# A change to a kernel

A Trainium2 kernel in raw Bass. Each change is traced through the code before it is run; then its result is given, and at the end why.

## The inputs

From the reference program:

~~~python
kernel_name = 'mk_early_fusion_d1_tok_img1024_r4_e52a6f'
~~~

The reference program's inputs, by name, type and shape:

~~~text
x: float32 [32, 3, 64, 64]
txt: float32 [32, 128, 256]
L0_tok_W: float32 [256, 768]
L0_tok_b: float32 [256]
L0_tok_pos_emb: float32 [16, 256]
L0_attn_time_decay: float32 [256]
L0_attn_time_first: float32 [256]
L0_attn_time_mix: float32 [256]
L0_attn_Wk: float32 [256, 256]
L0_attn_Wv: float32 [256, 256]
L0_attn_Wr: float32 [256, 256]
L0_attn_Wo: float32 [256, 256]
L0_ffn_w_gate: float32 [768, 256]
L0_ffn_w_up: float32 [768, 256]
L0_ffn_w_down: float32 [256, 768]
~~~

## The kernel

This version passes the check below. Parts that the changes do not touch are left out, as marked.

~~~python
from contextlib import ExitStack
import concourse.bass as bass
from concourse import mybir
ALU = mybir.AluOpType
ACT = mybir.ActivationFunctionType
F32 = mybir.dt.float32
I16 = mybir.dt.int16
U16 = mybir.dt.uint16
I32 = mybir.dt.int32
F16 = mybir.dt.float16
AX = mybir.AxisListType
ABSMAX = bass.bass_isa.ReduceOp.max
P = 128
C = 256
CH = C // P
B = 32
NTXT = 128
NIMG = 16
T = NTXT + NIMG
TP = T + 1
PS = 16
CIN = 3
IMG = 64
PX = IMG // PS
KT = CIN * PS * PS // P
HID = 768
M = HID // P
BLK = 32
SEQS = 2
W = CH * SEQS * TP
HW = SEQS * TP
CT = SEQS * NTXT
NCH = B // SEQS
ICH = B * NIMG // CT
NALL = NCH + ICH
# ... lines 36 to 42 stand in the diff
QMAX = 32767.0
WMAX = 7.0
TINY = 1e-12
SIGQ = 65536.0
EXPONENT = 0x7F800000
HEAD = 2.0 ** -11
def fused_block(nc, x, txt, tok_w, tok_b, pos, tdecay, tfirst, tmix, wk, wv, wr, wo, wg, wu, wd, out):
    ctx = ExitStack()
    with ctx:
        def sb(name, shape, dt=F32):
            return ctx.enter_context(nc.sbuf_tensor(name, shape, dt))
        def sem(name):
            return ctx.enter_context(nc.semaphore(name))
        h2_dram = nc.dram_tensor("h2_scratch", [NALL, P, 2 * C], F32).ap()
        XQ = sb("XQ", [P, NALL * 2 * C])
        WT = sb("WT", [P, 3 * CH * HID])
        BIG = sb("BIG", [P, M * TOK])
        WORK = sb("WORK", [P, 10240])
        used = {"BIG": 0, "WORK": 0}
        def cut(where, size):
            region = BIG if where == "BIG" else WORK
            at = used[where]
            used[where] = at + size
            return region[:, at:at + size]
        decay_row = cut("BIG", W)
        parts = [WT[:, k * HID:(k + 1) * HID].bitcast(F16) for k in range(6)]
        wgT = [w.rearrange("p (h o) -> p h o", h=CH) for w in parts[0:2]]
        wuT = [w.rearrange("p (h o) -> p h o", h=CH) for w in parts[2:4]]
        wdT = [w.rearrange("p (m o) -> p m o", m=M) for w in parts[4:6]]
        gate = BIG[:, :].rearrange("p (m t) -> p m t", m=M)
# ... lines 73 to 98 left out
        assert used["BIG"] <= M * TOK and used["WORK"] <= 10240, used
        def h2_of(i, p):
            return xn[1] if isinstance(i, int) and i == NALL - 1 else h2[p]
        def x2_of(i, p):
            return xn[0] if isinstance(i, int) and i == NALL - 1 else x2[p]
        xint = xn[0].bitcast(I16)
        U = 3 * FT // 2
        gq = [WORK[:, k * U:(k + 1) * U].bitcast(I16).rearrange("p (m t) -> p m t", m=3) for k in range(2)]
        sq = [WORK[:, (2 + k) * U:(3 + k) * U].bitcast(U16).rearrange("p (m t) -> p m t", m=3) for k in range(2)]
        sg = [WORK[:, (4 + 2 * k) * U:(6 + 2 * k) * U].rearrange("p (m t) -> p m t", m=3) for k in range(2)]
        up_kept = WORK[:, 8 * U:8 * U + M * FT].rearrange("p (m t) -> p m t", m=M)
        g2q, uq = gq, [s.bitcast(I16) for s in sq]
        OU = M * CT // 2
        oq = [WORK[:, k * OU:(k + 1) * OU].bitcast(I16).rearrange("p (m t) -> p m t", m=M) for k in range(2)]
        res = [WORK[:, 2 * OU + k * 2 * C:2 * OU + (k + 1) * 2 * C] for k in range(2)]
        op = [[XQ[:, (2 * k + n) * OU:(2 * k + n + 1) * OU].bitcast(F16).rearrange("p (m t) -> p m t", m=M)
               for n in range(2)] for k in range(2)]
        h2r = [XQ[:, 4 * OU + k * 2 * C:4 * OU + (k + 1) * 2 * C] for k in range(2)]
        ident = sb("ident", [P, P])
        sel = sb("sel", [PX + 1, P])
        chan = sb("chan", [P, 3, CH])
        decay = sb("decay", [P, CH])
        dec1 = sb("dec1", [P, CH])
        first = sb("first", [P, CH])
        omt = sb("omt", [P, CH])
        epsc = sb("epsc", [P, 1])
# ... lines 125 to 130 stand in the diff
        nm = [sb(f"nm{k}", [P, 4]) for k in range(3)]
        mn = [sb(f"mn{k}", [P, 4]) for k in range(3)]
        ve = [sb(f"ve{k}", [P, 4]) for k in range(3)]
        xmax = sb("xmax", [P, NALL])
        gmax = sb("gmax", [P, 4, NU])
        amax = sb("amax", [P, 8])
        tot = sb("tot", [P, 8])
        sc = sb("sc", [P, 16])
        bmax = sb("bmax", [P, 3, M * C // BLK])
        brec = sb("brec", [P, 3, M * C // BLK])
        wloc = sb("wloc", [P, 4])
        wtot = sb("wtot", [P, 4])
        wpow = sb("wpow", [P, 4])
        wunit = sb("wunit", [P, 4])
        wfac = sb("wfac", [P, 4])
        PSUM = ctx.enter_context(nc.psum_tensor("PSUM", [P, 8, 512], F32))
        KB, VB, RB, TEXT_T, TEXT_O = PSUM[:, 0:2, 0:SEQS * T], PSUM[:, 2:4, 0:SEQS * T], PSUM[:, 4:6, 0:SEQS * T], 6, 7
        def t_bank(i):
            return 2 + i - NCH if isinstance(i, int) and i >= NCH else TEXT_T
        def o_bank(i):
            return i - NCH if isinstance(i, int) and i >= NCH else TEXT_O
        S = {}
        for name in """ident wtok_in attn_in ffn_in0 ffn_in1 ffn_in2 ximg_in0 ximg_in1 ximg_in2 x_patch sel chan_in pos_in txt_in0 txt_in1
            decay_e decay_n decay_first omt_ready epsc_ready zeroed
            prep_t prep_e prep_hi prep_lo wloc wtot wdeq
            tok_psum img_h img_st img_mv img_ve img_rs img_nm img_xn img_t img_e img_re
            st1 mv1 ve rs nm xn1 t1 xp_txt xp_img am_ready ax_ready xm_ready k_psum v_psum r_psum
            exp_k tanh_r ke_min kv_ready pn pd fk wkv z_ready u_ready den num rec rw rimg
            o_psum h2_ready st2 mv2 x2_ready t2 xq_ready x2_max h2_out0 h2_out1
            loc tot scal chain xi xh xl g_psum g_sb g_max gq_ready sg_ready sq_ready g2_ready g2_max
            u_psum u_max u_kept d_psum uq_ready g2q_ready o_ready o_max
            oq_ready oh_ready ol_ready y_psum res_ready h2_in0 h2_in1 out0 out1 out_img""".split():
            S[name] = sem(name)
        block = ctx.enter_context(nc.Block())
        def loop(eng, count, body):
# ... lines 166 to 176 stand in the diff
        def col(name, n=1):
            k = SCALARS.index(name)
            return sc[:, k:k + n]
        def later(j):
            return not (isinstance(j, int) and j == 0)
        def prep_jobs():
            jobs = []
            r = raw_tok.rearrange("p (h i) -> p h i", h=CH)
            for f in range(0, KT, 2):
                srcs = [r[:, h, (f + d) * P:(f + d + 1) * P] for d in range(2) for h in range(CH)]
                jobs.append((srcs, wtokT[:, f:f + 2, :], "wtok_in", 16))
            r = x_patch.rearrange("p (x f) -> p x f", x=PX)
            for f in range(KT):
                srcs = [r[:, g, f * P:(f + 1) * P] for g in range(PX)]
                jobs.append((srcs, xT[:, f, :], "x_patch", f // 2 + 1))
            for n in range(4):
                r = raw_attn[n].rearrange("p (h i) -> p h i", h=CH)
                srcs = [r[:, oh, ih * P:(ih + 1) * P] for ih in range(CH) for oh in range(CH)]
                jobs.append((srcs, projT[n], "attn_in", 64))
            for n, dst in ((0, wgT), (1, wuT)):
                r = raw_ffn[n].rearrange("p (m i) -> p m i", m=M)
                for m in range(0, M, 2):
                    srcs = [r[:, m + d, ih * P:(ih + 1) * P] for ih in range(CH) for d in range(2)]
                    jobs.append((srcs, [w[:, :, m * P:(m + 2) * P] for w in dst], "wdeq", n + 1))
            r = raw_ffn[2].rearrange("p (h i) -> p h i", h=CH)
            for m in range(0, M, 2):
# ... lines 203 to 209 left out
        NATTJ = NTOKJ + 4
        NLATE = NATTJ + M // 2
        def prep_bank(n):
            return n % 4 if n < NLATE else (6, 7, 0, 1, 2, 3)[n - NLATE]
        def bank_view(n):
            return PSUM[:, prep_bank(n), :].rearrange("p (a b) -> p a b", a=2)
        @block.sync
        def _(sp):
# ... lines 218 to 228 left out
            def load_txt(j):
                for p in range(2):
                    if later(j):
                        sp.wait_ge(S[f"txt_in{p}"], 16 * j)
                    sp.dma_start(XQ[:, bass.ds((2 * j + p) * 2 * C, 2 * C)].rearrange("p (s c) -> p s c", s=SEQS),
                                 tv[bass.ds(2 * j + p, 1)].rearrange("n t s c -> (n t) s c")).then_inc(S[f"txt_in{p}"], 16)
            load_txt(0)
            for n, (wsrc, parts) in enumerate(((wg, M), (wu, M), (wd, CH))):
                sp.dma_start(raw_ffn[n].rearrange("p (m f) -> p m f", m=parts),
                             wsrc.rearrange("(m p) f -> p m f", p=P)).then_inc(S[f"ffn_in{n}"], 16)
            with sp.Fori(1, NCH // 2) as j:
                load_txt(j)
            with sp.Fori(0, NALL // 2 - 1) as j:
                for p in range(2):
                    sp.wait_ge(S["h2_ready"], 2 * j + p + 1)
                    sp.dma_start(h2_dram[bass.ds(2 * j + p, 1)].rearrange("n p c -> (n p) c"),
                                 h2[p]).then_inc(S[f"h2_out{p}"], 16)
            for i in range(NALL - 2, NALL):
                sp.wait_ge(S["h2_ready"], i + 1)
                sp.dma_start(h2_dram[i], h2_of(i, i % 2)).then_inc(S[f"h2_out{i % 2}"], 16)
            for p in range(2):
                sp.wait_ge(S[f"h2_out{p}"], 16 * (NALL // 2))
            sp.wait_ge(S["d_psum"], M * (NF - 1))
# ... lines 252 to 254 left out
            with sp.Fori(0, NCH // 2) as j:
                for p in range(2):
                    sp.wait_ge(S["res_ready"], 2 * j + p + 1)
                    sp.dma_start(ov[bass.ds(2 * j + p, 1), NIMG:T].rearrange("n t s c -> (n t) s c"),
                                 res[p].rearrange("p (s c) -> p s c", s=SEQS)).then_inc(S[f"out{p}"], 16)
                    sp.dma_start(h2r[p], h2_dram[bass.ds(2 * j + 2 + p, 1)].rearrange("n p c -> (n p) c")
# ... lines 261 to 270 left out
        def _(pool):
# ... lines 272 to 281 left out
            nc.gpsimd.memset(epsc[:], K_EPS).then_inc(S["zeroed"], 1)
# ... lines 283 to 287 left out
            def norm_rows(k, a, b, names, i):
# ... lines 289 to 292 left out
                nc.gpsimd.tensor_scalar(mn[k][:, a:b], mv[k][:, a:b, 0], -1.0, None, ALU.mult).then_inc(s_ve, 1)
                pool.wait_ge(s_ve, 2 * i + 2)
                pool.wait_ge(s_rs, i + 1)
                nc.gpsimd.tensor_tensor(nm[k][:, a:b], mn[k][:, a:b], rs[k][:, a:b], ALU.mult).then_inc(s_nm, 1)
            def norm(e, p, s1=True, s4=True):
                if s1:
                    pool.wait_ge(S["mv1"], e + 1)
                    if not (isinstance(e, int) and e < 2):
                        pool.wait_ge(S["xn1"], SEQS * (e - 1))
                if s4:
                    pool.wait_ge(S["mv2"], e - 3)
                    if not (isinstance(e, int) and e < 6):
                        pool.wait_ge(S["x2_ready"], SEQS * (e - 5))
                norm_rows(p, 0 if s1 else SEQS, 2 * SEQS if s4 else SEQS, ("ve", "rs", "nm"), e)
            def img_columns(i, p):
                if not (isinstance(i, int) and i < 2):
                    pool.wait_ge(S["xm_ready"], i - 1)
                nc.gpsimd.tensor_copy(
                    xp[p].rearrange("p (h s t) -> p h s t", h=CH, t=TP)[:, :, :, 1:1 + NIMG],
                    ximgT[:, :, bass.ds(SEQS * i, SEQS), :]).then_inc(S["xp_img"], 1)
# ... lines 313 to 321 left out
            def numerator(i, p):
# ... lines 323 to 326 left out
                nc.gpsimd.tensor_tensor(Pn[p][:, 0:W - 1], Pn[p][:, 0:W - 1], u[p][:, 1:W], ALU.mult).then_inc(S["num"], 1)
            def keep_img(i, p):
                pool.wait_ge(S["rw"], i + 1)
                nc.gpsimd.tensor_copy(rimgT[:, :, bass.ds(SEQS * i, SEQS), :],
# ... lines 331 to 362 left out
            with pool.Fori(2, NCH // 2 - 2) as j:
# ... lines 364 to 370 left out
            for k in range(NCH - 1, NALL):
# ... lines 372 to 381 left out
        def _(pe):
            pe.wait_ge(S["ident"], 2)
            def prep(a, b):
                for n in range(a, b):
                    srcs, dst, src_sem, val = JOBS[n]
                    pe.wait_ge(S[src_sem], val)
                    before = n - 4
                    if before >= NATTJ:
                        pe.wait_ge(S["prep_lo"], before - NATTJ + 1)
                    elif before >= 0:
                        pe.wait_ge(S["prep_e"], before + 1)
                    for k, s in enumerate(srcs):
                        last = nc.tensor.transpose(PSUM[:, prep_bank(n), k * P:(k + 1) * P], s, ident[:])
                    last.then_inc(S["prep_t"], 1)
            def tok(f):
                pe.wait_ge(S["prep_e"], NTOKW + f + 1)
                for g in range(PX):
                    nc.tensor.matmul(PSUM[:, 4 + g, 0:C], xT[:, f, g * P:(g + 1) * P], wtokT[:, f, :],
                                     start=(f == 0), stop=False)
            def tok_pos():
                pe.wait_ge(S["pos_in"], 32)
                pe.wait_ge(S["sel"], 2)
                for g in range(PX):
                    nc.tensor.matmul(PSUM[:, 4 + g, 0:C], sel[:], pos_bias[0:PX + 1, g, :],
                                     start=False, stop=True).then_inc(S["tok_psum"], 1)
            def transpose_chunk(src, done, bank=TEXT_T):
                for h in range(CH):
                    for s in range(SEQS):
                        at = (h * SEQS + s) * P
                        last = nc.tensor.transpose(PSUM[:, bank, at:at + P], src[:, s * C + h * P:s * C + (h + 1) * P], ident[:])
                last.then_inc(done, 1)
            def t1(i, p):
                pe.wait_ge(S["xn1"], SEQS * (i + 1))
                if not (isinstance(i, int) and i < 5):
                    pe.wait_ge(S["xq_ready"], i - 4)
                elif i > 0:
                    pe.wait_ge(S["xp_txt"], i)
                transpose_chunk(xn[p], S["t1"])
            def kvr(i, p, which=(0, 1, 2)):
                pe.wait_ge(S["xm_ready"], i + 1)
                first_one = isinstance(i, int) and i == 0
                for n in which:
# ... lines 424 to 426 left out
                    for oh in range(CH):
                        for ih in range(CH):
                            last = nc.tensor.matmul(PSUM[:, bank + oh, 0:SEQS * T], projT[n][:, ih, oh * P:(oh + 1) * P],
                                                    xm[p][:, ih * SEQS * T:(ih + 1) * SEQS * T],
                                                    start=(ih == 0), stop=(ih == CH - 1))
                    last.then_inc(S[s], 1)
            def wo_txt(i, p):
                pe.wait_ge(S["rw"], i + 1)
                if not (isinstance(i, int) and i == 0):
                    pe.wait_ge(S["h2_ready"], i)
                r = Pn[p].rearrange("p (h s t) -> p h s t", h=CH, t=TP)
                for s in range(SEQS):
                    for ih in range(CH):
                        last = nc.tensor.matmul(PSUM[:, TEXT_O, s * C:(s + 1) * C], r[:, ih, s, NIMG:T], projT[3][:, ih, :],
                                                start=(ih == 0), stop=(ih == CH - 1))
                last.then_inc(S["o_psum"], 1)
            def wo_img(k):
                pe.wait_ge(S["rimg"], NCH)
                r = rimgT.rearrange("p h s (y x) -> p h x (s y)", x=PX)
                for s in range(SEQS):
                    for ih in range(CH):
                        last = nc.tensor.matmul(PSUM[:, o_bank(NCH + k), s * C:(s + 1) * C],
                                                r[:, ih, k * SEQS + s, :], projT[3][:, ih, :],
                                                start=(ih == 0), stop=(ih == CH - 1))
                last.then_inc(S["o_psum"], 1)
            def t2(i, p, xp_count):
                pe.wait_ge(S["x2_ready"], SEQS * (i + 1))
                pe.wait_ge(S["xp_txt"], xp_count)
                if not (isinstance(i, int) and (i == 0 or i >= NCH)):
# ... lines 456 to 477 left out
            prep(NATTJ, NLATE)
            pe.wait_ge(S["img_xn"], PX)
            for k in range(ICH):
                for h in range(CH):
                    for s in range(SEQS):
                        at = (h * SEQS + s) * P
                        last = nc.tensor.transpose(PSUM[:, 4 + k, at:at + P],
                                                   h2[k][:, s * C + h * P:s * C + (h + 1) * P], ident[:])
                last.then_inc(S["img_t"], 1)
            t1(0, 0)
            t1(1, 1)
            pe.wait_ge(S["prep_lo"], NLATE - NATTJ)
# ... lines 490 to 495 left out
            with pe.Fori(2, NCH // 2 - 2) as j:
# ... lines 497 to 506 left out
            for i in range(NCH - 1, NALL):
                t2(i, i % 2, NCH)
            xq = XQ[:, :].bitcast(F16).rearrange("p (j r h t) -> p j r h t", j=NF, h=CH, t=CT)
            PAIRS = [(0, 0), (0, 1), (1, 0)]
            def product(j, wT, done, freed):
                for m in range(M):
                    freed(j, m)
                    for ih in range(CH):
                        for k, (a, b) in enumerate(PAIRS):
                            last = nc.tensor.matmul(PSUM[:, m, :], wT[a][:, ih, m * P:(m + 1) * P],
                                                    xq[:, bass.ds(j, 1), 2 * b:2 * b + 2, ih, :].rearrange("p j r t -> p (j r) t"),
                                                    start=(ih == 0 and k == 0), stop=(ih == CH - 1 and k == len(PAIRS) - 1))
                    last.then_inc(done, 1)
            def gate_free(j, m):
                if later(j):
                    pe.wait_ge(S["g_sb"], M * j - M + m + 1)
            def gate_step(j):
                pe.wait_ge(S["xh"], j + 1)
                pe.wait_ge(S["xl"], j + 1)
                product(j, wgT, S["g_psum"], gate_free)
            pe.wait_ge(S["xq_ready"], NALL)
            loop(pe, NF, gate_step)
            for n in range(NLATE, NJ):
                if prep_bank(n) < M:
                    pe.wait_ge(S["g_sb"], M * (NF - 1) + prep_bank(n) + 1)
                srcs, dst, src_sem, val = JOBS[n]
                pe.wait_ge(S[src_sem], val)
                for k, s in enumerate(srcs):
                    last = nc.tensor.transpose(PSUM[:, prep_bank(n), k * P:(k + 1) * P], s, ident[:])
                last.then_inc(S["prep_t"], 1)
            def up_max_free(j, m):
                if later(j):
                    if m % 3 == 0:
                        pe.wait_ge(S["u_max"], 2 * j - 1 + m // 3)
                elif m < 4:
                    pe.wait_ge(S["prep_lo"], NLATE + 3 + m - NATTJ)
                else:
                    pe.wait_ge(S["g_sb"], M * (NF - 1) + m + 1)
            loop(pe, NF, lambda j: product(j, wuT, S["u_psum"], up_max_free))
# ... lines 546 to 554 stand in the diff
                    pe.wait_ge(S["ol_ready"], 2 * j + p + 1)
                    if later(j):
                        pe.wait_ge(S["res_ready"], 2 * j - 1 + p)
                    for s in range(SEQS):
                        for m in range(M):
                            for k, (b, a) in enumerate(PAIRS):
                                last = nc.tensor.matmul(PSUM[:, p, s * C:(s + 1) * C], op[p][b][:, m, s * P:(s + 1) * P],
                                                        wdT[a][:, m, :], start=(m == 0 and k == 0),
                                                        stop=(m == M - 1 and k == len(PAIRS) - 1))
                    last.then_inc(S["y_psum"], 1)
            pe.wait_ge(S["uq_ready"], NU)
            loop(pe, NALL // 2, down_step)
        @block.scalar
        def _(act):
            act.dma_start(chan[:, 0, :], tdecay.rearrange("(h p) -> p h", p=P),
                          allow_slow_non_contiguous=True).then_inc(S["chan_in"], 16)
            act.dma_start(chan[:, 1, :], tfirst.rearrange("(h p) -> p h", p=P),
                          allow_slow_non_contiguous=True).then_inc(S["chan_in"], 16)
            act.dma_start(chan[:, 2, :], tmix.rearrange("(h p) -> p h", p=P),
                          allow_slow_non_contiguous=True).then_inc(S["chan_in"], 16)
            act.wait_ge(S["chan_in"], 48)
            nc.scalar.activation(dec1[:], chan[:, 0, :], ACT.Exp).then_inc(S["decay_e"], 1)
            nc.scalar.activation(first[:], chan[:, 1, :], ACT.Exp).then_inc(S["decay_first"], 1)
            nc.scalar.activation(omt[:], chan[:, 2, :], ACT.Copy, bias=1.0, scale=-1.0).then_inc(S["omt_ready"], 1)
            act.wait_ge(S["decay_e"], 1)
            nc.scalar.activation(decay[:], dec1[:], ACT.Exp, scale=-1.0).then_inc(S["decay_n"], 1)
            def prep(a, b):
                for n in range(a, b):
                    dst = JOBS[n][1]
                    act.wait_ge(S["prep_t"], n + 1)
                    if NTOKW <= n < NTOKJ:
                        nc.scalar.copy(dst, PSUM[:, prep_bank(n), :]).then_inc(S["prep_e"], 1)
                    elif n < NATTJ:
                        nc.scalar.copy(dst, bank_view(n)).then_inc(S["prep_e"], 1)
                    else:
                        nc.scalar.copy(dst[0], bank_view(n)).then_inc(S["prep_hi"], 1)
            def normalise(dst, src, k, first_col, e, s_out):
                act.wait_ge(S["nm"], e + 1)
                for s in range(SEQS):
                    c = first_col + s
                    nc.scalar.activation(dst[:, s * C:(s + 1) * C], src(s), ACT.Identity, bias=nm[k][:, c:c + 1],
                                         scale=rs[k][:, c:c + 1]).then_inc(s_out, 1)
            def a1(i, p):
                if not (isinstance(i, int) and i < 2):
                    act.wait_ge(S["t1"], i - 1)
                normalise(xn[p], lambda s: XQ[:, bass.ds(i * 2 * C + s * C, C)], p, 0, i, S["xn1"])
            def a2x(i, p):
                act.wait_ge(S["t1"], i + 1)
                if not (isinstance(i, int) and i < 2):
                    act.wait_ge(S["xm_ready"], i - 1)
                cols = xp[p].rearrange("p (h s t) -> p h s t", h=CH, t=TP)
                nc.scalar.copy(cols[:, :, :, 1 + NIMG:TP],
                               PSUM[:, TEXT_T, :].rearrange("p (h s t) -> p h s t", h=CH, t=NTXT)).then_inc(S["xp_txt"], 1)
            def a2m(i, p):
# ... lines 609 to 611 left out
                for h in range(CH):
                    nc.scalar.activation(am[p][:, h * HW:(h + 1) * HW], xp[p][:, h * HW:(h + 1) * HW], ACT.Copy,
                                         scale=omt[:, h:h + 1]).then_inc(S["am_ready"], 1)
                if not (isinstance(i, int) and i < 2):
                    act.wait_ge(S["r_psum"], i - 1)
                for h in range(CH):
                    nc.scalar.activation(xm[p][:, h * SEQS * T:(h + 1) * SEQS * T].rearrange("p (s t) -> p s t", t=T),
                                         cols[:, h, :, 1:TP], ACT.Copy, scale=chan[:, 2, h:h + 1]).then_inc(S["ax_ready"], 1)
            def a3f(i, p):
                act.wait_ge(S["pn"], i + 1)
                for h in range(CH):
                    nc.scalar.activation(kv[p][:, h * HW:(h + 1) * HW], kv[p][:, h * HW:(h + 1) * HW], ACT.Copy,
                                         scale=first[:, h:h + 1]).then_inc(S["fk"], 1)
            def a3k(i, p):
                act.wait_ge(S["k_psum"], i + 1)
                if not (isinstance(i, int) and i < 2):
# ... lines 628 to 631 left out
            def a3r(i, p):
                act.wait_ge(S["r_psum"], i + 1)
                if not (isinstance(i, int) and i < 2):
                    act.wait_ge(S["num"], i - 1)
                cols = u[p].rearrange("p (h s t) -> p h s t", h=CH, t=TP)
                nc.scalar.activation(cols[:, :, :, 1:TP], RB.rearrange("p h (s t) -> p h s t", t=T), ACT.Tanh,
                                     scale=0.5).then_inc(S["tanh_r"], 1)
                act.wait_ge(S["tanh_r"], i + 1)
                nc.scalar.activation(u[p], u[p], ACT.Copy, scale=0.5, bias=0.5).then_inc(S["u_ready"], 1)
            def a3z(i, p):
                act.wait_ge(S["ke_min"], i + 1)
                if not (isinstance(i, int) and i < 2):
                    act.wait_ge(S["rw"], i - 1)
                for h in range(CH):
                    n = HW if h < CH - 1 else HW - 1
                    nc.scalar.activation(z[p][:, h * HW:h * HW + n], ke[p][:, h * HW + 1:h * HW + 1 + n], ACT.Identity,
                                         bias=epsc[:], scale=first[:, h:h + 1]).then_inc(S["z_ready"], 1)
            def a4(i, p):
                act.wait_ge(S["h2_ready"], i + 1)
                if not (isinstance(i, int) and (i < 2 or i == NALL - 1)):
# ... lines 652 to 654 left out
            def a5(i, p):
                act.wait_ge(S["t2"], i + 1)
                nc.scalar.copy(XQ[:, bass.ds(i * 2 * C, 2 * C)], PSUM[:, t_bank(i), :]).then_inc(S["xq_ready"], 1)
# ... lines 658 to 678 left out
            for g in range(PX):
                nc.scalar.activation(h2[g // 2][:, (g % 2) * C:(g % 2 + 1) * C], PSUM[:, 4 + g, 0:C], ACT.Identity,
                                     bias=nm[2][:, g:g + 1], scale=rs[2][:, g:g + 1]).then_inc(S["img_xn"], 1)
            prep(NATTJ, NLATE)
            for k in range(ICH):
                act.wait_ge(S["img_t"], k + 1)
                nc.scalar.copy(ximgT.rearrange("p h s (y x) -> p h x (s y)", x=PX)[:, :, SEQS * k:SEQS * (k + 1), :],
                               PSUM[:, 4 + k, :].rearrange("p (h x t) -> p h x t", h=CH, x=SEQS)).then_inc(S["img_e"], 1)
# ... lines 687 to 692 left out
            a3k(0, 0)
            a3r(0, 0)
            step(0, 0, s5=False)
            step(1, 1, s5=False)
            step(2, 0)
            step(3, 1)
            with act.Fori(2, NCH // 2 - 2) as j:
                for p in range(2):
                    step(2 * j + p, p)
            step(NCH - 4, 0)
            step(NCH - 3, 1)
            step(NCH - 2, 0, text=False)
            step(NCH - 1, 1, nxt=False, text=False)
            a4(NCH - 2, 0)
            a5(NCH - 2, 0)
            a4(NCH - 1, 1)
            for k in range(NCH, NALL):
                a4(k, k % 2)
                a5(k - 1, (k - 1) % 2)
            a5(NALL - 1, 1)
            with act.Fori(0, NF) as j:
                for m in range(M):
                    act.wait_ge(S["g_psum"], M * j + m + 1)
                    nc.scalar.copy(gate[:, m, bass.ds(j * FT, FT)], PSUM[:, m, :]).then_inc(S["g_sb"], 1)
# ... lines 717 to 742 stand in the diff
                nc.scalar.activation(g2q[p][:, 0:b - a], gate[:, a:b, bass.ds(j * FT, FT)], ACT.Copy,
                                     scale=col("g2_factor")).then_inc(S["g2q_ready"], 1)
                if up is PSUM:
                    act.wait_ge(S["d_psum"], M * j + b)
# ... lines 747 to 758 stand in the diff
                    n = 2 * j + p
                    if later(j):
                        act.wait_ge(S["ol_ready"], n - 1)
                    nc.scalar.activation(oq[p], gate[:, :, bass.ds(n * CT, CT)], ACT.Copy,
                                         scale=col("o_factor")).then_inc(S["oq_ready"], 1)
            act.wait_ge(S["scal"], 3)
            loop(act, NALL // 2, product_integers)
        @block.vector
        def _(dve):
            links = [0]
            def link(ins):
                links[0] += 1
                ins.then_inc(S["chain"], 1)
                dve.wait_ge(S["chain"], links[0])
            dve.wait_ge(S["decay_n"], 1)
            link(nc.vector.memset(decay_row[:], 1.0))
            dr = decay_row[:].rearrange("p (h s t) -> p h s t", h=CH, t=TP)
            for h in range(CH):
                link(nc.vector.tensor_scalar(decay_row[:, h * HW:(h + 1) * HW], decay_row[:, h * HW:(h + 1) * HW],
                                             decay[:, h:h + 1], None, ALU.mult))
            link(nc.vector.memset(dr[:, :, :, 0], 0.0))
            xp_view = x_patch.rearrange("p (x c i k) -> p c x i k", x=PX, c=CIN, i=PS)
            for c in range(CIN):
                dve.wait_ge(S[f"ximg_in{c}"], 16)
                nc.vector.tensor_copy(xp_view[:, c], x_rows[:, c]).then_inc(S["x_patch"], 1)
            def weight_steps(n):
                dve.wait_ge(S[f"ffn_in{n}"], 16)
                wb = raw_ffn[n].rearrange("p (k b) -> p k b", b=BLK)
                link(nc.vector.tensor_reduce(bmax[:, n, :], wb, AX.X, ALU.max, apply_absolute_value=True))
                link(nc.vector.tensor_scalar(bmax[:, n, :], bmax[:, n, :], 1.0 / WMAX, TINY, ALU.mult, ALU.max))
                nc.vector.tensor_reduce(wloc[:, n:n + 1], bmax[:, n, :], AX.X, ALU.max).then_inc(S["wloc"], 1)
                link(nc.vector.reciprocal(brec[:, n, :], bmax[:, n, :]))
            def weight_units(n):
# ... lines 792 to 794 left out
                link(nc.vector.tensor_scalar(wunit[:, a:b], wpow[:, a:b], HEAD, None, ALU.mult))
                link(nc.vector.reciprocal(wfac[:, a:b], wunit[:, a:b]))
            def weight_values(n):
                wb = raw_ffn[n].rearrange("p (k b) -> p k b", b=BLK)
                wi = wint.rearrange("p (k b) -> p k b", b=BLK)
                link(nc.vector.tensor_tensor(wi, wb, brec[:, n, :].unsqueeze(2).to_broadcast([P, CH * HID // BLK, BLK]), ALU.mult))
                link(nc.vector.tensor_scalar(bmax[:, n, :], bmax[:, n, :], wfac[:, n:n + 1], None, ALU.mult))
                link(nc.vector.tensor_scalar(wi, wi, WMAX, -WMAX - 1.0, ALU.min, ALU.max))
                nc.vector.tensor_tensor(wb, wi, bmax[:, n, :].unsqueeze(2).to_broadcast([P, CH * HID // BLK, BLK]),
                                        ALU.mult).then_inc(S["wdeq"], 1)
            def weight_low(a, b):
                for n in range(a, b):
                    dve.wait_ge(S["prep_hi"], n - NATTJ + 1)
                    nc.vector.tensor_tensor(JOBS[n][1][1], bank_view(n), JOBS[n][1][0], ALU.subtract).then_inc(S["prep_lo"], 1)
# ... lines 809 to 816 left out
            def s1(i, p, j):
                dve.wait_ge(S[f"txt_in{p}"], 16 * (j + 1))
                if not (isinstance(i, int) and i < 2):
                    dve.wait_ge(S["nm"], i - 1)
                stats(p, lambda s: XQ[:, bass.ds(i * 2 * C + s * C, C)], 0, S["st1"], S["mv1"], i)
            def s3a(i, p):
# ... lines 823 to 826 left out
                if not (isinstance(i, int) and i < 2):
# ... lines 828 to 830 left out
                nc.vector.tensor_tensor(cols, VB.rearrange("p h (s t) -> p h s t", t=T), kcols, ALU.mult).then_inc(S["kv_ready"], 1)
                if not (isinstance(i, int) and i < 2):
                    dve.wait_ge(S["den"], i - 1)
                nc.vector.tensor_tensor_scan(Pd[p], decay_row[:], ke[p], 0.0, ALU.mult, ALU.add).then_inc(S["pd"], 1)
                dve.wait_ge(S["kv_ready"], i + 1)
                if not (isinstance(i, int) and i < 2):
                    dve.wait_ge(S["o_psum"], i - 1)
                    dve.wait_ge(S["rimg"], i - 1)
                nc.vector.tensor_tensor_scan(Pn[p], decay_row[:], kv[p], 0.0, ALU.mult, ALU.add).then_inc(S["pn"], 1)
            def s3b(i, p):
# ... lines 841 to 844 left out
                nc.vector.tensor_tensor(Pn[p][:, 0:W - 1], Pn[p][:, 0:W - 1], z[p][:, 0:W - 1], ALU.mult).then_inc(S["rw"], 1)
            def s4a(i, p, j):
                dve.wait_ge(S["o_psum"], i + 1)
                if isinstance(i, int) and i == NALL - 1:
                    pass
                elif not (isinstance(i, int) and i < 2):
                    dve.wait_ge(S["x2_ready"], SEQS * (i - 1))
                    dve.wait_ge(S[f"h2_out{p}"], 16 * j)
                elif i < 2:
                    dve.wait_ge(S["img_t"], i + 1)
                nc.vector.tensor_tensor(h2_of(i, p), PSUM[:, o_bank(i), :], XQ[:, bass.ds(i * 2 * C, 2 * C)], ALU.add).then_inc(S["h2_ready"], 1)
                dve.wait_ge(S["h2_ready"], i + 1)
                if not (isinstance(i, int) and i < 2):
                    dve.wait_ge(S["nm"], i + 3)
                stats(p, lambda s: h2_of(i, p)[:, s * C:(s + 1) * C], SEQS, S["st2"], S["mv2"], i)
            def s4b(i, p):
                dve.wait_ge(S["x2_ready"], SEQS * (i + 1))
                nc.vector.tensor_reduce(xmax[:, bass.ds(i, 1)], x2_of(i, p), AX.X, ALU.max, apply_absolute_value=True).then_inc(S["x2_max"], 1)
            def step(i, p, j, s4=True, a3=True):
# ... lines 864 to 866 left out
                if not (isinstance(i, int) and i < 3):
# ... lines 868 to 878 left out
            for g in range(PX):
                dve.wait_ge(S["tok_psum"], g + 1)
                nc.vector.bn_stats(st[2][:, g, :], PSUM[:, 4 + g, 0:C]).then_inc(S["img_st"], 1)
# ... lines 882 to 885 left out
            for g in range(PX):
                nc.vector.tensor_copy(XQ[:, NCH * 2 * C + g * C:NCH * 2 * C + (g + 1) * C], PSUM[:, 4 + g, 0:C]).then_inc(S["img_h"], 1)
# ... lines 888 to 890 left out
            weight_low(NATTJ, NLATE)
# ... lines 892 to 896 left out
            with dve.Fori(2, NCH // 2 - 2) as j:
# ... lines 898 to 908 left out
            for k in range(NCH - 1, NALL):
                s4b(k, k % 2)
            dve.wait_ge(S["x2_max"], NALL)
            def largest(n, rows, meanwhile=None):
                for k, src in rows:
                    ins = nc.vector.tensor_reduce(amax[:, k:k + 1], src, AX.X, ALU.max)
                ins.then_inc(S["loc"], 1)
                if meanwhile:
                    meanwhile()
                dve.wait_ge(S["tot"], n + 1)
            def step_sizes(what, k, n=1):
                step, unit, factor = (col(what + w, n) for w in ("_step", "_unit", "_factor"))
                link(nc.vector.tensor_tensor(step, tot[:, k:k + n], unit, ALU.mult))
                link(nc.vector.tensor_scalar(step, step, 1.0 / QMAX, TINY, ALU.mult, ALU.max))
                link(nc.vector.reciprocal(factor, step))
                nc.vector.tensor_tensor(factor, factor, unit, ALU.mult).then_inc(S["scal"], 1)
            largest(0, ((0, xmax[:]),))
            link(nc.vector.tensor_scalar(col("x_step"), tot[:, 0:1], 1.0 / QMAX, TINY, ALU.mult, ALU.max))
            link(nc.vector.reciprocal(col("x_recip"), col("x_step")))
            dve.wait_ge(S["xq_ready"], NALL)
            parts_of_x = XQ[:, :].bitcast(F16).rearrange("p (j r t) -> p j r t", j=NF, r=2)
            def x_parts(j):
                if later(j):
                    dve.wait_ge(S["xl"], j)
                nc.vector.tensor_scalar(xint, XQ[:, bass.ds(j * 4 * C, 4 * C)], col("x_recip"), None, ALU.mult).then_inc(S["xi"], 1)
                dve.wait_ge(S["xi"], j + 1)
                hi = parts_of_x[:, bass.ds(j, 1), 0].rearrange("p j t -> p (j t)")
                lo = parts_of_x[:, bass.ds(j, 1), 1].rearrange("p j t -> p (j t)")
                nc.vector.tensor_copy(hi, xint).then_inc(S["xh"], 1)
                dve.wait_ge(S["xh"], j + 1)
                nc.vector.tensor_tensor(lo, xint, hi, ALU.subtract).then_inc(S["xl"], 1)
            loop(dve, NF, x_parts)
            weight_steps(2)
            weight_units(2)
# ... lines 943 to 958 stand in the diff
            weight_low(NLATE + 3, NJ)
# ... lines 960 to 1004 stand in the diff
            link(nc.vector.tensor_tensor(col("out_step"), col("o_step"), wunit[:, 2:3], ALU.mult))
            def to_float(j, p):
                n = 2 * j + p
                dve.wait_ge(S["oq_ready"], n + 1)
                if later(j):
                    dve.wait_ge(S["y_psum"], n - 1)
                nc.vector.tensor_copy(op[p][0], oq[p]).then_inc(S["oh_ready"], 1)
                dve.wait_ge(S["oh_ready"], n + 1)
                nc.vector.tensor_tensor(op[p][1], oq[p], op[p][0], ALU.subtract).then_inc(S["ol_ready"], 1)
            def result(j, p):
                dve.wait_ge(S["y_psum"], 2 * j + p + 1)
                dve.wait_ge(S[f"h2_in{p}"], 16 * (j + 1))
                if later(j):
                    dve.wait_ge(S[f"out{p}"], 16 * j)
                nc.vector.scalar_tensor_tensor(res[p], PSUM[:, p, :], col("out_step"), h2r[p], ALU.mult, ALU.add).then_inc(S["res_ready"], 1)
            def down(j):
                to_float(j, 1)
                result(j, 0)
                to_float(j + 1, 0)
                result(j, 1)
            dve.wait_ge(S["d_psum"], M * (NF - 1))
            to_float(0, 0)
            loop(dve, NALL // 2 - 1, down)
            jl = NALL // 2 - 1
# ... lines 1029 to 1048 left out
~~~

## The check

Each version is built for the chip and then run in the instruction-level simulator with its race detector on. The run must end, and the outputs must be finite and agree with the reference within bounds. A version can fail by a data race, a semaphore race, a deadlock, NaN or inf, wrong values, a read of memory that it has not written, or a refusal by the build. The simulator fills memory that was never written with NaN and refuses most reads of bytes that still belong to an earlier tile.

## Change 1, to the kernel above

~~~diff
--- before.py
+++ after.py
@@ -36,7 +36,7 @@
 TOK = NALL * CT
 FT = 2 * CT
 NF = TOK // FT
-NU = 2 * NF + 2
+NU = 2 * NF + 4
 LN_EPS = 1e-5
 K_EPS = 1e-16
 EXP_CLAMP = 1.1420073898156842e26
@@ -125,6 +125,7 @@
         mhalf = sb("mhalf", [P, 4])
         lneps = sb("lneps", [P, 4])
         scratch = sb("scratch", [P, 1])
+        warm = sb("warm", [P, 1])
         st = [sb(f"st{k}", [P, 4, 6]) for k in range(3)]
         mv = [sb(f"mv{k}", [P, 4, 2]) for k in range(3)]
         rs = [sb(f"rs{k}", [P, 4]) for k in range(3)]
@@ -166,11 +167,14 @@
             body(0)
             with eng.Fori(1, count) as j:
                 body(j)
-        def units(j, last=NF - 1, before=0):
+        def units(j, before=0):
             n = 2 * j + before
-            if isinstance(j, int) and j == last:
-                return [(n, 0, 0, 3), (n + 1, 1, 3, 4), (n + 2, 0, 4, 5), (n + 3, 1, 5, 6)]
             return [(n, 0, 0, 3), (n + 1, 1, 3, 6)]
+        def first_units():
+            return [(0, 0, 0, 1), (1, 1, 1, 2), (2, 0, 2, 3), (3, 1, 3, 6)]
+        def last_units(j, before=0):
+            n = 2 * j + before
+            return [(n, 0, 0, 3), (n + 1, 1, 3, 4), (n + 2, 0, 4, 5), (n + 3, 1, 5, 6)]
         SCALARS = ("x_step", "x_recip", "gate_unit", "gate_step", "gate_recip", "gate_factor",
                    "up_unit", "g2_unit", "up_step", "g2_step", "up_factor", "g2_factor",
                    "o_unit", "o_step", "o_factor", "out_step")
@@ -546,9 +550,14 @@
             def up_free(j, m):
                 if not later(j):
                     pe.wait_ge(S["u_kept"], m + 1)
+                elif isinstance(j, int):
+                    pe.wait_ge(S["uq_ready"], min(m, 3) + 1)
                 elif m % 3 == 0:
-                    pe.wait_ge(S["uq_ready"], 2 * j + 1 + m // 3)
-            loop(pe, NF - 1, lambda j: product(j, wuT, S["d_psum"], up_free))
+                    pe.wait_ge(S["uq_ready"], 2 * j + 3 + m // 3)
+            for j in range(2):
+                product(j, wuT, S["d_psum"], up_free)
+            with pe.Fori(2, NF - 1) as j:
+                product(j, wuT, S["d_psum"], up_free)
             def down_step(j):
                 for p in range(2):
                     pe.wait_ge(S["oh_ready"], 2 * j + p + 1)
@@ -717,26 +726,30 @@
             for n in (NLATE, NLATE + 3):
                 act.wait_ge(S["prep_t"], n + 3)
                 prep(n, n + 3)
-            def gate_integers(j):
-                for p in range(2):
-                    n = 2 * j + p
-                    if later(j):
-                        act.wait_ge(S["g2_ready"], n - 1)
-                    nc.scalar.activation(gq[p], gate[:, 3 * p:3 * p + 3, bass.ds(j * FT, FT)], ACT.Copy,
-                                         scale=col("gate_factor")).then_inc(S["gq_ready"], 1)
-                    act.wait_ge(S["gq_ready"], n + 1)
-                    nc.scalar.activation(sg[p], gq[p], ACT.Sigmoid, scale=col("gate_step")).then_inc(S["sg_ready"], 1)
-                    act.wait_ge(S["sg_ready"], n + 1)
-                    nc.scalar.activation(sq[p], sg[p], ACT.Copy, scale=SIGQ).then_inc(S["sq_ready"], 1)
-                    if isinstance(j, int) and j == NF - 1:
-                        for m in range(3 * p, 3 * p + 3):
-                            act.wait_ge(S["u_psum"], M * j + m + 1)
-                            nc.scalar.copy(up_kept[:, m, :], PSUM[:, m, :]).then_inc(S["u_kept"], 1)
+            def gate_integers(n, p, a, b, j):
+                if not (isinstance(n, int) and n < 2):
+                    act.wait_ge(S["g2_ready"], n - 1)
+                q, g, r = gq[p][:, 0:b - a], sg[p][:, 0:b - a], sq[p][:, 0:b - a]
+                nc.scalar.activation(q, gate[:, a:b, bass.ds(j * FT, FT)], ACT.Copy,
+                                     scale=col("gate_factor")).then_inc(S["gq_ready"], 1)
+                act.wait_ge(S["gq_ready"], n + 1)
+                nc.scalar.activation(g, q, ACT.Sigmoid, scale=col("gate_step")).then_inc(S["sg_ready"], 1)
+                act.wait_ge(S["sg_ready"], n + 1)
+                nc.scalar.activation(r, g, ACT.Copy, scale=SIGQ).then_inc(S["sq_ready"], 1)
+            nc.scalar.activation(warm[:], epsc[:], ACT.Sigmoid)
             act.wait_ge(S["scal"], 1)
             for p in range(2):
                 act.wait_ge(S[f"h2_out{p}"], 16 * (NALL // 2))
-            loop(act, NF - 1, gate_integers)
-            gate_integers(NF - 1)
+            for unit in first_units():
+                gate_integers(*unit, 0)
+            with act.Fori(1, NF - 1) as j:
+                for unit in units(j, 2):
+                    gate_integers(*unit, j)
+            for n, p, a, b in units(NF - 1, 2):
+                gate_integers(n, p, a, b, NF - 1)
+                for m in range(a, b):
+                    act.wait_ge(S["u_psum"], M * (NF - 1) + m + 1)
+                    nc.scalar.copy(up_kept[:, m, :], PSUM[:, m, :]).then_inc(S["u_kept"], 1)
             def factors(n, p, a, b, j, up):
                 if not (isinstance(n, int) and n < 2):
                     act.wait_ge(S["o_ready"], n - 1)
@@ -747,12 +760,14 @@
                 nc.scalar.activation(uq[p][:, 0:b - a], up[:, a:b, :], ACT.Copy,
                                      scale=col("up_factor")).then_inc(S["uq_ready"], 1)
             act.wait_ge(S["scal"], 2)
-            for p in range(2):
-                factors(p, p, 3 * p, 3 * p + 3, NF - 1, up_kept)
-            with act.Fori(0, NF - 2) as j:
-                for unit in units(j, before=2):
+            for unit in first_units():
+                factors(*unit, 0, PSUM)
+            for unit in units(0, 4):
+                factors(*unit, NF - 1, up_kept)
+            with act.Fori(1, NF - 2) as j:
+                for unit in units(j, 4):
                     factors(*unit, j, PSUM)
-            for unit in units(NF - 2, last=NF - 2, before=2):
+            for unit in last_units(NF - 2, 4):
                 factors(*unit, NF - 2, PSUM)
             def product_integers(j):
                 for p in range(2):
@@ -943,16 +958,17 @@
             weight_values(2)
             link(nc.vector.tensor_tensor(col("gate_unit"), col("x_step"), wunit[:, 0:1], ALU.mult))
             link(nc.vector.tensor_tensor(col("up_unit"), col("x_step"), wunit[:, 1:2], ALU.mult))
-            def gate_max(j):
-                for n, p, a, b in units(j):
-                    dve.wait_ge(S["g_sb"], M * j + b)
-                    nc.vector.tensor_reduce(gmax[:, 0, bass.ds(n, 1)], gate[:, a:b, bass.ds(j * FT, FT)],
-                                            AX.XY, ALU.max, apply_absolute_value=True).then_inc(S["g_max"], 1)
+            def gate_max(n, p, a, b, j):
+                dve.wait_ge(S["g_sb"], M * j + b)
+                nc.vector.tensor_reduce(gmax[:, 0, bass.ds(n, 1)], gate[:, a:b, bass.ds(j * FT, FT)],
+                                        AX.XY, ALU.max, apply_absolute_value=True).then_inc(S["g_max"], 1)
             with dve.Fori(0, NF - 1) as j:
-                gate_max(j)
-            gate_max(NF - 1)
-            dve.wait_ge(S["g_max"], NU)
-            largest(1, ((1, gmax[:, 0, 0:NU]),), lambda: weight_low(NLATE, NLATE + 3))
+                for unit in units(j):
+                    gate_max(*unit, j)
+            for unit in last_units(NF - 1):
+                gate_max(*unit, NF - 1)
+            dve.wait_ge(S["g_max"], 2 * NF + 2)
+            largest(1, ((1, gmax[:, 0, 0:2 * NF + 2]),), lambda: weight_low(NLATE, NLATE + 3))
             step_sizes("gate", 1)
             dve.wait_ge(S["scal"], 1)
             link(nc.vector.tensor_scalar(col("g2_unit"), col("gate_step"), 1.0 / SIGQ, None, ALU.mult))
@@ -960,45 +976,64 @@
             def up_max(j, p, up):
                 nc.vector.tensor_reduce(gmax[:, 1, bass.ds(2 * j + p, 1)], up[:, 3 * p:3 * p + 3, :], AX.XY, ALU.max,
                                         apply_absolute_value=True).then_inc(S["u_max"], 1)
-            def gate_times_sigmoid(j, p):
-                n = 2 * j + p
+            def gate_times_sigmoid(n, p, a, b, j):
                 dve.wait_ge(S["sq_ready"], n + 1)
-                g = gate[:, 3 * p:3 * p + 3, bass.ds(j * FT, FT)]
-                nc.vector.tensor_tensor(g, gq[p], sq[p], ALU.mult).then_inc(S["g2_ready"], 1)
+                nc.vector.tensor_tensor(gate[:, a:b, bass.ds(j * FT, FT)], gq[p][:, 0:b - a], sq[p][:, 0:b - a],
+                                        ALU.mult).then_inc(S["g2_ready"], 1)
+            def g2_max(n, p, a, b, j):
                 dve.wait_ge(S["g2_ready"], n + 1)
-                nc.vector.tensor_reduce(gmax[:, 2, bass.ds(n, 1)], g, AX.XY, ALU.max,
+                nc.vector.tensor_reduce(gmax[:, 2, bass.ds(n, 1)], gate[:, a:b, bass.ds(j * FT, FT)], AX.XY, ALU.max,
                                         apply_absolute_value=True).then_inc(S["g2_max"], 1)
-            with dve.Fori(0, NF - 1) as j:
-                for p in range(2):
-                    dve.wait_ge(S["u_psum"], M * j + 3 * p + 3)
+            for n, p, a, b in first_units():
+                gate_times_sigmoid(n, p, a, b, 0)
+                if b % 3 == 0:
+                    dve.wait_ge(S["u_psum"], b)
+                    up_max(0, p if b == 6 else 0, PSUM)
+                g2_max(n, p, a, b, 0)
+            with dve.Fori(1, NF - 1) as j:
+                for n, p, a, b in units(j, 2):
+                    gate_times_sigmoid(n, p, a, b, j)
+                    dve.wait_ge(S["u_psum"], M * j + b)
                     up_max(j, p, PSUM)
-                    gate_times_sigmoid(j, p)
-            for p in range(2):
-                gate_times_sigmoid(NF - 1, p)
-            for p in range(2):
-                dve.wait_ge(S["u_kept"], 3 * p + 3)
-                up_max(NF - 1, p, up_kept)
+                    g2_max(n, p, a, b, j)
+            first_half, second_half = units(NF - 1, 2)
+            gate_times_sigmoid(*first_half, NF - 1)
+            g2_max(*first_half, NF - 1)
+            dve.wait_ge(S["u_kept"], 3)
+            up_max(NF - 1, 0, up_kept)
+            gate_times_sigmoid(*second_half, NF - 1)
+            dve.wait_ge(S["u_kept"], 6)
+            up_max(NF - 1, 1, up_kept)
+            g2_max(*second_half, NF - 1)
             dve.wait_ge(S["u_max"], 2 * NF)
-            dve.wait_ge(S["g2_max"], 2 * NF)
-            largest(2, ((2, gmax[:, 1, 0:2 * NF]), (3, gmax[:, 2, 0:2 * NF])))
+            dve.wait_ge(S["g2_max"], 2 * NF + 2)
+            largest(2, ((2, gmax[:, 1, 0:2 * NF]), (3, gmax[:, 2, 0:2 * NF + 2])))
             step_sizes("up", 2, 2)
             dve.wait_ge(S["scal"], 2)
             link(nc.vector.tensor_tensor(col("o_unit"), col("g2_step"), col("up_step"), ALU.mult))
-            def product_max(n, p, a, b, j):
+            def gate_times_up(n, p, a, b, j):
                 dve.wait_ge(S["g2q_ready"], n + 1)
                 dve.wait_ge(S["uq_ready"], n + 1)
-                g = gate[:, a:b, bass.ds(j * FT, FT)]
-                nc.vector.tensor_tensor(g, g2q[p][:, 0:b - a], uq[p][:, 0:b - a], ALU.mult).then_inc(S["o_ready"], 1)
+                nc.vector.tensor_tensor(gate[:, a:b, bass.ds(j * FT, FT)], g2q[p][:, 0:b - a], uq[p][:, 0:b - a],
+                                        ALU.mult).then_inc(S["o_ready"], 1)
+            def o_max(n, p, a, b, j):
                 dve.wait_ge(S["o_ready"], n + 1)
-                nc.vector.tensor_reduce(gmax[:, 3, bass.ds(n, 1)], g, AX.XY, ALU.max,
+                nc.vector.tensor_reduce(gmax[:, 3, bass.ds(n, 1)], gate[:, a:b, bass.ds(j * FT, FT)], AX.XY, ALU.max,
                                         apply_absolute_value=True).then_inc(S["o_max"], 1)
-            for p in range(2):
-                product_max(p, p, 3 * p, 3 * p + 3, NF - 1)
-            with dve.Fori(0, NF - 2) as j:
-                for unit in units(j, before=2):
-                    product_max(*unit, j)
-            for unit in units(NF - 2, last=NF - 2, before=2):
-                product_max(*unit, NF - 2)
+            def behind(sequence, before):
+                for now in sequence:
+                    gate_times_up(*now)
+                    if before:
+                        o_max(*before)
+                    before = now
+                return before
+            start = [(*unit, 0) for unit in first_units()] + [(*unit, NF - 1) for unit in units(0, 4)] \
+                + [(*unit, 1) for unit in units(1, 4)]
+            behind(start, None)
+            with dve.Fori(2, NF - 2) as j:
+                behind([(*unit, j) for unit in units(j, 4)], (*units(j - 1, 4)[1], j - 1))
+            last = behind([(*unit, NF - 2) for unit in last_units(NF - 2, 4)], (*units(NF - 3, 4)[1], NF - 3))
+            o_max(*last)
             dve.wait_ge(S["o_max"], NU)
             largest(3, ((4, gmax[:, 3, 0:NU]),))
             step_sizes("o", 4)
~~~

### Trace

1. Hunks in order, with NCH=16, NALL=18, TOK=4608, FT=512, NF=9, M=6.
 - `NU` goes from 20 to 22; it sizes `gmax` and the final waits.
 - `warm` is a new [P,1] tensor in SBUF.
 - `units(j, before)` loses its split form; `first_units` (1,1,1,3 planes) and `last_units` (3,1,1,1) are new.
 - PE `up_free`: waits on `uq_ready` change, trips 0 and 1 are unrolled, then Fori(2, 8). Banks 0-5.
 - ACT `gate_integers` takes (n,p,a,b,j), and a `warm` Sigmoid is added. It touches `gq`, `sg`, `sq`, `up_kept`.
 - ACT `factors` order becomes j=0, 8, 1..6, 7.
 - DVE `gate_max` uses explicit units and a count of 2*NF+2.
 - DVE sigmoid product, `up_max` and `g2_max` are reordered; the product with up has its `o_max` delayed by one unit.

2. Space. XQ 36864, WT 18432, BIG 110592, WORK 40960: 206848 bytes. Rounding each small tensor to 32 bytes: ident and sel 1024, chan 32, decay/dec1/first/omt 128, epsc 32, mhalf/lneps/scratch/warm 128, st 288, mv 96, rs/nm/mn/ve 384, xmax 96, gmax 4*22*4=352, amax/tot/sc 128, bmax and brec 1152, the five w tensors 160. That is 4000, total 210848. The Trainium skill's SBUF page leaves about 208 KiB. The sum fits by about 2,000 bytes; growth is about 64.

3. Gate maxima. The Fori over j=0..7 uses n=0..15, then `last_units(8)` uses n=16..19. That makes 20 increments of `g_max`, and `dve.wait_ge(S["g_max"], 2 * NF + 2)` is 20. The reduction reads `gmax[:, 0, 0:2 * NF + 2]`, all written. Columns 20 and 21 of that row stay unwritten and unread.

4. ACT `gate_integers`. First units are n=0..3 with p 0,1,0,1 over planes 0:1, 1:2, 2:3, 3:6. The Fori j=1 gives n=4,5, j=4 gives 10,11 and j=7 gives 16,17; the tail gives 18,19. Unit n waits `S["g2_ready"], n - 1`, so the DVE has finished reading `gq` and `sq` of unit n-2. `sg[p]` is reused too: was its read by the Copy of n-2 finished? The DVE's product n-2 waited `S["sq_ready"], n + 1` for its own n, which that Copy raises on completion. Closed. For n=0 and 1 the guard is `n < 2`, with `scal` and `h2_out` waited first as before, so old WORK contents are no worse placed.

5. `warm`: `nc.scalar.activation(warm[:], epsc[:], ACT.Sigmoid)` reads [P,1] and writes [P,1] in SBUF, legal for ACT. Who writes `epsc`? The Pool `memset(epsc[:], K_EPS)`, raising `zeroed`. ACT already used `bias=epsc[:]` in `a3z` for every chunk, earlier in its queue. The lines that hold ACT's wait on it are left out, but the new read stands behind those `a3z` reads, so it inherits whichever wait orders them. Nobody reads `warm`, and the neighbours write other bytes.

6. DVE during the up pass. First trip: product 0, max 0; product 1, max 1; product 2, then b=3: wait `u_psum` 3, `up_max(0, 0)`; product 3, b=6: wait `u_psum` 6, `up_max(0, 1)`. `u_max` becomes 2. PE trip 1 needs `u_max` 1 at m=0 and 2 at m=3: exactly the readers of banks 0-2 and 3-5. Middle trip j=4: `up_max` writes columns 8 and 9; PE j=5 needs 9 and 10, which match. Could they block each other? DVE at j needs `u_psum` 6j+3; PE gives it once `u_max` is 2j-1, raised in trip j-1. ACT unit n needs product n-2 only. No cycle.

7. Tail of that pass. ACT does unit 18, then copies banks 0-2 after `u_psum` 49..51, then unit 19, then banks 3-5. DVE does product 18, its max, waits `u_kept` 3, takes the up max, then product 19 and waits `u_kept` 6. ACT's unit 19 needs `g2_ready` 18, from product 17, already past. PE trip 8 needs `u_max` 15 and 16, from j=7. No cycle. Counts: `u_max` 18, `g2_max` 20, equal to the waits, and the reductions read 0:18 and 0:20, all written.

8. `factors`. First units with j=0 are n=0..3 from PSUM; `units(0, 4)` is n=4,5 with slice 8 and `up_kept`; Fori j=1..6 is n=6..17; `last_units(7, 4)` is n=18..21. Total 22 = NU, and every slice 0..8 occurs once. The wait `S["d_psum"], M * j + b` is 1,2,3,6 for j=0, and 9,12 for j=1. Units n=0,1 reuse `gq` as `g2q` without a wait, but `scal` 2 follows the DVE's last product, so those readers are done.

9. PE `up_free`. Trip 0 waits `u_kept` m+1, so bank m has been copied out. Trip 1: `min(m, 3) + 1` gives 1,2,3,4,4,4; bank 0 was read by unit 0, bank 1 by unit 1, bank 2 by unit 2, banks 3-5 by unit 3. Exact. Trip 2: m=0 waits 7, m=3 waits 8; slice 1 is n=6 and 7, hence counts 7 and 8. Trip 7: 17 and 18; slice 6 is n=16 and 17. Does the bank rule hold? The Trainium skill's PSUM page asks for semaphores per bank and quadrant; each PE write to a bank follows its ACT reader's completion, and ACT reads follow `d_psum`. Closed. The interleaved slice-8 units need nothing of PE, so order 0, 8, 1 only gives PE time.

10. Delayed `o_max`. `start` holds n=0..3 (j=0), 4,5 (j=8), 6,7 (j=1); every unit but 7 gets its maximum, leaving 7 pending. Fori trip j=2: before is `(*units(j - 1, 4)[1], j - 1)`, n=2+4+1=7, slice 1, planes 3:6. Right. Trip 4: before is n=11, slice 3, the second unit of j=3. After trip 6, unit 17 is pending; `units(NF - 3, 4)[1]` gives 17 with slice 6. Then 18..21, and `o_max(*last)` covers 21. Total 22. Each maximum waits `o_ready` n+1, so the DVE's same-engine read after write, which the VectorE page of the skill says needs a semaphore, is covered.

11. Does the delay let ACT overwrite anything? ACT's `g2q` and `uq` reuse depends on `o_ready`, raised by the product; `o_max` reads only `gate`, and ACT writes nothing in `gate` there. The product of n+1 writes another slice or planes.

12. Shapes and indices. `gq[p][:, 0:b - a]` is [P,1,512] or [P,3,512], as is `gate[:, a:b, ...]`. Inputs lie in SBUF over all partitions. The offset `(j - 1) * FT` in a `bass.ds` is an affine expression of the loop variable, at least 512 and at most 2560 here; n there is 7 to 15, within 22. `*unit` before positional arguments is valid Python.

13. Afterwards: `uq_ready` NU=22 is reached, `d_psum` still ends at 48, so the DMA of h2 into XQ and `to_float` start under the same conditions. `product_integers` waits `scal` 3, which follows all 22 `o_max`; `oq` then overwrites a `gq` region whose readers are done.

14. No fault was found. The riskiest new access is PE's trip-1 write to banks 0-5 after the one-plane units, closed by `pe.wait_ge(S["uq_ready"], min(m, 3) + 1)`; next is the carried `o_max` in the Fori, closed by its indices. What remains is the left-out lines and the builder's handling of `j - 1` offsets. The forecast is that the version passes.

Verdict before the run: it passes the check (chance of passing: 93 in 100).

### Result

The version passed the check.

## Why change 1 passed

A near version failed with a data race:

~~~text
RaceCondition: Single-core race (core 0)
WRITE(sc) without proper synchronization with prior op READ(sc) which is Activation instruction #368, but this WRITE is only synchronized with Activation instructions through #364.
Prior Instruction I-2361 : ACT Activation out=[dt.int16@WORK_set:[[20480, 128], [1, 512]]] in=[dt.float32@BIG_set:[[27648, 128], [1, 512]], 0, dt.float32@sc_set+5:[[16, 128], [1, 1]], 0] func=ActivationFunctionType.Copy  update:S[gq_ready]++1
Current Instruction I-3277 : DVE Reciprocal wait:S[chain]>=37 out=[dt.float32@sc_set+5:[[16, 128], [1, 1]]] in=[dt.float32@sc_set+3:[[16, 128], [1, 1]]]  update:S[chain]++1
~~~

From that version to this one:

~~~diff
--- before.py
+++ after.py
@@ -737,4 +737,8 @@
                 act.wait_ge(S["sg_ready"], n + 1)
                 nc.scalar.activation(r, g, ACT.Copy, scale=SIGQ).then_inc(S["sq_ready"], 1)
+            nc.scalar.activation(warm[:], epsc[:], ACT.Sigmoid)
+            act.wait_ge(S["scal"], 1)
+            for p in range(2):
+                act.wait_ge(S[f"h2_out{p}"], 16 * (NALL // 2))
             for unit in first_units():
                 gate_integers(*unit, 0)
@@ -1026,5 +1030,5 @@
             start = [(*unit, 0) for unit in first_units()] + [(*unit, NF - 1) for unit in units(0, 4)] \
                 + [(*unit, 1) for unit in units(1, 4)]
-            last = behind(start, None)
+            behind(start, None)
             with dve.Fori(2, NF - 2) as j:
                 behind([(*unit, j) for unit in units(j, 4)], (*units(j - 1, 4)[1], j - 1))
~~~

The easiest place to break was ACT's first read of `gate_factor`. It must follow the DVE's whole `step_sizes("gate", 1)`: two writes of the step, `link(nc.vector.reciprocal(factor, step))`, then the multiply that raises `scal`. The rebuilt block keeps `act.wait_ge(S["scal"], 1)` ahead of `gate_integers(*unit, 0)`. ACT then starts only after the finished factor, and the earlier factor writes precede it through `chain`.

The near version lacks that wait, the `h2_out` waits and the warm-up. Its message names ACT I-2361, a Copy into WORK with a 512-element innermost run, reading `sc_set+5`, and DVE I-3277, a Reciprocal from `sc_set+3` into `sc_set+5`. In `SCALARS`, index 3 is `gate_step` and index 5 is `gate_factor`, so the pair is the gate Copy and the factor's reciprocal. Nothing orders that read against that write; `gq_ready` tells later ACT instructions only about ACT.

The deciding rule comes from the code and the message. The Trainium skill's overview adds that engines run in parallel and are ordered only by semaphores. Whether the lost `h2_out` waits would also race is not shown, since the near version lacked them too but its message reports only `sc`; the tile layout behind them is left out. The `last =` difference is inert, because `last` is assigned again before `o_max(*last)`.

On a chip. No chip run of this version is shown, and a pass in the simulator leaves that open.

The trace in hindsight. The forecast was right. Steps 3 and 6 to 10 decided it: recounted, the 20 gate, 18 up, 20 g2 and 22 final units match their waits, trip 1 of PE waits 1,2,3,4,4,4, and the carried unit is 7 at j=2 and 17 after j=6. The space total of 210848 bytes also recounts.

Step 4 used `scal` only for old WORK contents and never asked who writes `gate_factor` before ACT reads it, which is the risk the near run exposes. Step 5 rested on left-out lines for ACT's wait on `zeroed`, and step 13 leaned on the left-out lines about the h2 load. The pass settles, for the simulator, the `epsc` read and the `j - 1` offsets.

To carry over. When a loop on one engine is rewritten into explicit units, check that the one-time waits before it survive, especially the wait for a scalar operand that another engine computes, and not only the per-unit buffer waits.
